# A change to a kernel

A Trainium2 kernel in Tile. Each change is traced through the code before it is run; then its result is given, and at the end why.

## The inputs

From the reference program:

~~~python
kernel_name = 'mk_xattn_ffn_d4_seqx_r8_9a5f14'
~~~

The reference program's inputs, by name, type and shape:

~~~text
x: float32 [32, 64, 256]
ctx_2048: float32 [32, 64, 256]
L0_xattn_gamma: float32 []
L0_ffn_gate_w: float32 [704, 256]
L0_ffn_up_w: float32 [704, 256]
L0_ffn_down_w: float32 [256, 704]
L0_ffn_gate_s: float32 [704]
L0_ffn_up_s: float32 [704]
L0_ffn_down_s: float32 [256]
L1_xattn_Wq: float32 [256, 256]
L1_xattn_bq: float32 [256]
L1_xattn_Wkv: float32 [256, 512]
L1_xattn_bkv: float32 [512]
L1_xattn_Wp: float32 [256, 256]
L1_xattn_bp: float32 [256]
L1_ffn_wq: float32 [256, 2048]
L1_ffn_bq: float32 [2048]
L1_ffn_wk: float32 [256, 2048]
L1_ffn_bk: float32 [2048]
L1_ffn_wv: float32 [256, 2048]
L1_ffn_bv: float32 [2048]
L1_ffn_wo: float32 [2048, 256]
L1_ffn_bo: float32 [256]
L1_ffn_ln1_w: float32 [256]
L1_ffn_ln1_b: float32 [256]
L1_ffn_ln2_w: float32 [256]
L1_ffn_ln2_b: float32 [256]
L1_ffn_w_gate: float32 [256, 4]
L1_ffn_we1: float32 [4, 256, 256]
L1_ffn_be1: float32 [4, 256]
L1_ffn_we2: float32 [4, 256, 256]
L1_ffn_be2: float32 [4, 256]
L2_xattn_w_in: float32 [192, 64]
L2_xattn_b_in: float32 [192]
L2_xattn_w_out: float32 [64, 64]
L2_xattn_b_out: float32 [64]
L2_xattn_w_ct: float32 [64, 64]
L2_xattn_b_ct: float32 [64]
L2_ffn_w1: float32 [1024, 256]
L2_ffn_g1: float32 [256]
L2_ffn_w2: float32 [1024, 256]
L2_ffn_g2: float32 [256]
L2_ffn_w3: float32 [256, 1024]
L2_ffn_g3: float32 [1024]
L3_ffn_gate_w: float32 [8, 256]
L3_ffn_w_gate: float32 [8, 256, 176]
L3_ffn_w_up: float32 [8, 256, 176]
L3_ffn_w_down: float32 [8, 176, 256]
L3_ffn_sw_gate: float32 [256, 352]
L3_ffn_sw_up: float32 [256, 352]
L3_ffn_sw_down: float32 [352, 256]
~~~

## The kernel

This version passes the check below. Parts that the changes do not touch are left out, as marked.

~~~python
from contextlib import ExitStack
import numpy as np
import concourse.bass as bass
import concourse.tile as tile
from concourse import mybir
from concourse._compat import with_exitstack
F32 = mybir.dt.float32
BF = mybir.dt.bfloat16
I16 = mybir.dt.int16
AF = mybir.ActivationFunctionType
ALU = mybir.AluOpType
AX = mybir.AxisListType
PSUM = bass.MemoryType.PSUM
P = 128
T = 2048
D = 256
NT = T // P
NG = 4
RND = 1.5 * 2.0**23
NEG = -1.0e30
# ... lines 21 to 24 left out
def tile_net(ctx: ExitStack, tc: tile.TileContext, a: dict, out: bass.AP):
    nc = tc.nc
    V, S, G, PE = nc.vector, nc.scalar, nc.gpsimd, nc.tensor
# ... lines 28 to 32 left out
    identb = const.tile([P, P], BF, name="identb")
    V.tensor_copy(identb, ident)
    rev = const.tile([P, 8], F32, name="rev")
    nc.sync.dma_start(rev, a["c_rev"])
    ones = const.tile([P, P], F32, name="ones")
    G.memset(ones, 1.0)
    mhalf = const.tile([P, 8], F32, name="mhalf")
    G.memset(mhalf, -0.5)
    xs = [const.tile([P, D], F32, name=f"x{i}") for i in range(NT)]
    cs = [const.tile([P, D], F32, name=f"c{i}") for i in range(NT)]
    def fetch(i):
        nc.sync.dma_start(xs[i], a["x"][i * P : (i + 1) * P, :])
        nc.sync.dma_start(cs[i], a["ctx_2048"][i * P : (i + 1) * P, :])
    AHEAD = 5
    for i in range(AHEAD if STAGES[0] == "A" else NT):
        fetch(i)
    beside = []
    pending = []
    def side_of(stage):
        return ("left", "right")[STAGES.index(stage) % 2]
    between = []
    shared = {}
    def ln_stats(pool, srcs, nm=""):
        n = len(srcs)
        mv = pool.tile([P, n, 2], F32, name=f"mv{nm}")
        for j, src in enumerate(srcs):
            st = pool.tile([P, 6], F32, name="bnst")
            V.bn_stats(st, src)
            V.bn_aggr(mv[:, j, :], st)
        ve = pool.tile([P, n], F32, name="ve")
        V.tensor_scalar(ve, mv[:, :, 1], 1e-5, None, ALU.add)
        rstd = pool.tile([P, n], F32, name=f"rstd{nm}")
        G.tensor_tensor(rstd, ve, mhalf[:, :n], ALU.pow)
        return mv, rstd
    def ln_apply(dst, src, mv, rstd, j):
        V.tensor_scalar(dst, src, mv[:, j, 0:1], rstd[:, j : j + 1], ALU.subtract, ALU.mult)
    def transpose_to(psum, src, tag, name):
        tp = psum.tile([P, 2, P], F32, tag=tag, name=name)
        for c in range(2):
            PE.transpose(tp[:, c, :], src[:, c * P : (c + 1) * P], ident)
        return tp
    def bcast_row(pool, src, n, name):
        t = pool.tile([P, n], F32, name=name)
        nc.sync.dma_start(t, src.partition_broadcast(P) if len(src.shape) == 1 else src.to_broadcast([P, n]))
        return t
    def load(pool, shape, src, name, eng=None):
        t = pool.tile(shape, F32, name=name)
        (eng or nc.sync).dma_start(t, src)
        return t
    def top2(pool, p, n, e):
        masks, vals, cur = [], [], p
        for k in range(2):
            m = pool.tile([P, n], F32, name=f"t2m{k}")
            V.tensor_reduce(m, cur, AX.X, ALU.max)
            key = pool.tile([P, n, e], F32, name=f"t2k{k}")
            V.tensor_tensor(key, cur, bc(m, 2, [P, n, e]), ALU.is_equal)
            V.tensor_tensor(key, key, bc(rev[:, :e], 1, [P, n, e]), ALU.mult)
            km = pool.tile([P, n], F32, name=f"t2km{k}")
            V.tensor_reduce(km, key, AX.X, ALU.max)
            s = pool.tile([P, n, e], F32, name=f"t2s{k}")
            V.tensor_tensor(s, key, bc(km, 2, [P, n, e]), ALU.is_equal)
            masks.append(s)
            vals.append(m)
            if k == 0:
                cur = pool.tile([P, n, e], F32, name="t2p")
                V.scalar_tensor_tensor(cur, s, -4.0, p, ALU.mult, ALU.add)
        return masks, vals
    def softmax_small(pool, logits, n, e):
        m = pool.tile([P, n], F32, name="smm")
        V.tensor_reduce(m, logits, AX.X, ALU.max)
        d = pool.tile([P, n, e], F32, name="smd")
        V.tensor_tensor(d, logits, bc(m, 2, [P, n, e]), ALU.subtract)
        S.activation(d, d, AF.Exp)
        s = pool.tile([P, n], F32, name="sms")
        V.tensor_reduce(s, d, AX.X, ALU.add)
        V.reciprocal(s, s)
        p = pool.tile([P, n, e], F32, name="smp")
        V.tensor_tensor(p, d, bc(s, 2, [P, n, e]), ALU.mult)
        return p
    def operand_buffers(pool, k, b):
        pair = {}
# ... lines 114 to 119 stand in the diff
        k["shift"], k["mask"] = [], []
        for r in range(2):
            sh = pool.tile([P, 4, 32], F32, name=f"shift{r}")
# ... lines 123 to 139 stand in the diff
            for lc in range(2):
                for q in range(4):
# ... lines 142 to 150 stand in the diff
            k["mask"].append(m)
        yield
    def values_of(vmo, lc):
        return vmo[:, lc].rearrange("p c (q z) -> p c q z", z=40)[:, :, :, 0:8]
    def stacked(pool, k, dram, src, kind, i):
        t3 = pool.tile([P, 3, D], BF, name=f"t3{kind}")
        r = pool.tile([P, D], F32, name=f"tr{kind}")
        G.tensor_copy(t3[:, 0, :], src)
        G.tensor_tensor(r, src, t3[:, 0, :], ALU.subtract)
        yield
        G.tensor_copy(t3[:, 1, :], r)
        G.tensor_tensor(t3[:, 2, :], r, t3[:, 1, :], ALU.subtract)
        d3 = dram.tile([P, 3, D], BF, name=f"d3{kind}")
        nc.sync.dma_start(d3, t3)
        return d3
    def stack_rows(k, d3, kind, i):
        st = k["st"][i % 4][kind]
        for a_ in range(3):
            for b_ in range(3):
                t = a_ if kind == "q" else b_
                m = 24 * a_ + 8 * b_
                nc.sync.dma_start(st[m : m + 8], d3[:, t, :].rearrange("(h d) c -> d h c", d=8))
    def stacks(pool, k, dram, q, kk, i):
        dq = yield from stacked(pool, k, dram, q, "q", i)
        yield
        dk = yield from stacked(pool, k, dram, kk, "k", i)
        stack_rows(k, dq, "q", i)
        yield
        stack_rows(k, dk, "k", i)
# ... lines 180 to 186 stand in the diff
            lo, hi = qr[qc]
            for hp in range(8):
                sc = psum.tile([P, 2, D], F32, tag="s1", name=f"s1_{i}_{qc}_{hp}", bufs=2)
                if band is not None:
                    PE.matmul(
                        sc[:, :, lo:hi], identb, band[:, qc, :, lo:hi], start=True, stop=False, skip_group_check=True,
# ... lines 193 to 199 stand in the diff
                yield
        tp = psum.tile([P, 2, P], F32, tag="tp", name=f"nmT_{i}")
# ... lines 202 to 226 stand in the diff
        S.activation(e[:, :, lo:hi], sc[:, :, lo:hi], AF.Exp, scale=scale)
        if band is not None:
            if lc == 0:
                parts = [((0, 64), 64, 1, -1), ((64, 192), 64 - 64, -1, 1)]
            else:
                parts = [((64, 192), 64 - 128 + 64, 1, -1), ((192, 256), 64 + 128 - 192, -1, 1)]
            for (s0, s1), base, step, chan in parts:
                G.affine_select(
                    e[:, :, s0:s1], e[:, :, s0:s1], [[0, 4], [step, s1 - s0]], ALU.is_ge, 0.0,
                    base=base, channel_multiplier=chan,
                )
        yield e
    def product_unit(o, vmo, e, band, u):
        q, lc = divmod(u, 2)
        lo, hi = banded(band)[lc]
        for c in range(4):
            PE.matmul(
                o[32 * c : 32 * c + 32, q // 2, lo:hi], vmo[:, lc, c, 32 * q : 32 * q + 32], e[:, c, lo:hi],
                start=u == 0, stop=q % 2 == 1 and lc == 1, skip_group_check=True,
            )
    def normalised(pool, psum, k, oc, i):
        den = psum.tile([P, D], F32, tag="tp", name=f"den_{i}")
        for r in range(2):
            PE.matmul(den, k["shift"][r], oc[:, r, :], start=r == 0, stop=r == 1)
        yield
        rd = pool.tile([P, D], F32, name="rd")
        for c in range(2):
            V.reciprocal(rd[:, c * P : (c + 1) * P], den[:, c * P : (c + 1) * P])
            yield
        num = pool.tile([P, D], F32, name="num")
        V.tensor_scalar(num, oc[:, 0, :], k["mask"][0], None, ALU.mult)
        V.scalar_tensor_tensor(num, oc[:, 1, :], k["mask"][1], num, ALU.mult, ALU.add)
        yield
# ... lines 260 to 305 stand in the diff
                if att:
                    es[att] = next(unit)
                if prod:
                    i, u = prod
                    if u == 0:
                        o[i] = psum.tile([P, 2, D], F32, tag="o", name=f"o_{i}", bufs=1)
# ... lines 312 to 318 stand in the diff
        return {"gamma": load(wp, [P, 1], a["L0_xattn_gamma"].to_broadcast([P, 1]), "gamma")}
    def run_A(w, side):
        with ExitStack() as es:
            cp = es.enter_context(tc.tile_pool(name="Ac", bufs=1, side=side))
            pool = es.enter_context(tc.tile_pool(name="Aw", bufs=2, side=side))
            dram = es.enter_context(tc.tile_pool(name="Ad", bufs=4, space=bass.MemoryType.DRAM))
            psum = es.enter_context(tc.tile_pool(name="Ap", bufs=1, space=PSUM))
            k = {}
            parts = attention_constants(cp, k)
            def prepare(i):
                if i < 4:
                    operand_buffers(cp, k, i)
                if i + AHEAD < NT:
                    fetch(i + AHEAD)
                if i == 3:
                    pending.pop()()
                ln = ln_stats(pool, [xs[i]])
                yield
                q = pool.tile([P, D], F32, name="q")
                ln_apply(q, xs[i], *ln, 0)
                yield
                yield
                yield
                yield from stacks(pool, k, dram, q, cs[i], i)
            def start(t):
                if t in (10, 12):
                    next(parts)
            def values(i):
                tp = transpose_to(psum, cs[i], "tp", f"cT_{i}")
                yield
                for lc in range(2):
                    V.tensor_copy(
                        values_of(k["vmo"][i % 2], lc), tp[:, lc, :].rearrange("p (c q d) -> p c q d", c=4, q=4)
                    )
                yield
            def finish(i, oc):
                rd = yield from normalised(pool, psum, k, oc, i)
                V.scalar_tensor_tensor(xs[i], rd, w["gamma"], xs[i], ALU.mult, ALU.add)
                yield
            attention_slots(pool, psum, k, None, SCALE8, prepare, values, finish, start)
    def load_B(wp):
        w = {}
        for nm in ("gate", "up"):
            w[nm] = load(wp, [P, 2, 704], a[f"L0_ffn_{nm}_w"].rearrange("(c p) n -> p c n", p=P), f"w{nm}")
            w[nm + "_s"] = load(wp, [P, 6], a[f"L0_ffn_{nm}_s"], f"s{nm}")
        dn = wp.tile([P, 6, D], F32, name="wdown")
        nc.sync.dma_start(dn[:, 0:5, :], a["L0_ffn_down_w"][0:640, :].rearrange("(c p) n -> p c n", p=P))
        nc.sync.dma_start(dn[0:64, 5, :], a["L0_ffn_down_w"][640:704, :])
        w["down"] = dn
        w["down_s"] = bcast_row(wp, a["L0_ffn_down_s"], D, "sdown")
        return w
    def run_B(w, side):
        with tc.tile_pool(name="Bw", bufs=2, side=side) as pool, tc.tile_pool(
            name="Bp", bufs=1, space=PSUM
        ) as psum:
            other, stats = beside.pop() if beside else (iter(()), iter(()))
            next(other, None)
            for g in range(NG):
                ids = range(4 * g, 4 * g + 4)
                xnT = norm_T(pool, psum, ids)
                hT = pool.tile([P, 6, 512], F32, name="hT")
                for ic in range(6):
                    m = P if ic < 5 else 64
                    gp = psum.tile([P, 512], F32, name="gp", bufs=2)
                    up = psum.tile([P, 512], F32, name="up", bufs=2)
                    for t, nm in ((gp, "gate"), (up, "up")):
                        for c in range(2):
                            PE.matmul(
                                t[:m], w[nm][:, c, ic * P : ic * P + m], xnT[:, c, :], start=c == 0, stop=c == 1
                            )
                    sg = pool.tile([P, 512], F32, name="sg")
                    S.activation(sg[:m], gp[:m], AF.Silu, scale=w["gate_s"][:m, ic : ic + 1])
                    V.scalar_tensor_tensor(
                        hT[:m, ic, :], up[:m], w["up_s"][:m, ic : ic + 1], sg[:m], ALU.mult, ALU.mult
                    )
                    next(other, None)
                for j, i in enumerate(ids):
                    op = psum.tile([P, D], F32, name="op")
                    for ic in range(6):
                        m = P if ic < 5 else 64
                        PE.matmul(
# ... lines 400 to 407 left out
    def norm_T(pool, psum, ids, src=None, wb=None, keep=None):
        src = xs if src is None else src
        mv, rstd = ln_stats(pool, [src[i] for i in ids])
        xnT = pool.tile([P, 2, 512], F32, name="xnT")
        for j, i in enumerate(ids):
            xn = pool.tile([P, D], F32, name="xn")
            ln_apply(xn, src[i], mv, rstd, j)
            if keep is not None:
# ... lines 416 to 418 left out
            if wb is None:
                S.copy(dst, tp)
            else:
                for c in range(2):
                    S.activation(
                        dst[:, c, :], tp[:, c, :], AF.Identity, bias=wb[1][:, c : c + 1], scale=wb[0][:, c : c + 1]
                    )
        return xnT
    def load_C(wp):
# ... lines 428 to 439 left out
        beside.append((keys_and_values(w), w["stats"]))
        return w
    def keys_and_values(w):
# ... lines 443 to 447 left out
        w["kT"] = kT = qkp.tile([P, 8, T], BF, name="kT")
        w["vz"] = vz = qkp.tile([P, NT, 4, 4, 64], BF, name="vz")
# ... lines 450 to 453 left out
        ) as pool, tc.tile_pool(name="C1p", bufs=1, space=PSUM) as psum:
            vall = vp.tile([P, NT, D], F32, name="vall")
            vm = vp.tile([P, D], F32, name="vmax")
            V.memset(vm, 0.0)
            for i in range(NT):
                tp = transpose_to(psum, cs[i], "kv", f"cT_{i}")
                cT = pool.tile([P, 2, P], F32, name="cT")
                S.copy(cT, tp)
# ... lines 462 to 473 left out
                V.tensor_scalar(kk, kk, RND, RND, ALU.add, ALU.subtract)
                G.tensor_tensor(k3, k3, bc(s, 2, [P, H, HD]), ALU.mult)
                kp = pool.tile([P, H, 4, HD], BF, name="kp")
                V.memset(kp[:, :, 3, :], 0.0)
                S.copy(kp[:, :, 0, :], k3)
                G.tensor_tensor(k3, k3, kp[:, :, 0, :], ALU.subtract)
                S.copy(kp[:, :, 1, :], k3)
                G.tensor_tensor(kp[:, :, 2, :], k3, kp[:, :, 1, :], ALU.subtract)
                tb = psum.tile([P, 8, P], BF, tag="tb", name=f"kTp_{i}")
                for hp in range(8):
                    PE.transpose(
                        tb[:, hp, :], kp[:, 2 * hp : 2 * hp + 2].rearrange("p h t d -> p (h t d)"), identb
# ... lines 486 to 506 left out
            for i in range(NT):
# ... lines 508 to 510 left out
            for b in range(4):
                V.tensor_scalar(
                    vz[:, :, :, b, 16 * b : 16 * b + 16], v5[:, :, :, b, :], RND, RND, ALU.add, ALU.subtract
# ... lines 514 to 530 left out
    def run_C(w, side):
        H, HD = 16, 16
        with ExitStack() as es:
# ... lines 534 to 536 left out
            es.enter_context(w["stack"])
# ... lines 538 to 540 left out
            qkp = es.enter_context(tc.tile_pool(name="Cqz", bufs=1, side=side))
            qz = [qkp.tile([P, H, P], BF, name=f"qz{b}") for b in range(2)]
# ... lines 543 to 550 left out
            ) as psum, tc.manual_schedule():
                sq, nsq, sums, av = {}, {}, {}, {}
                def queries(i):
# ... lines 554 to 560 left out
                    S.copy(xnT, tp)
                    yield
                    qp_ = psum.tile([P, D], F32, tag="tp", name=f"qps_{i}")
# ... lines 564 to 568 left out
                    S.copy(qq, qp_)
# ... lines 570 to 577 left out
                    qi = pool.tile([P, H, 4, HD], BF, name="qi")
                    G.tensor_scalar(qi, bc(q3, 2, [P, H, 4, HD]), -RND, 1.0, ALU.add, ALU.mult)
                    yield
                    tb = psum.tile([P, 8, P], BF, tag="tp", name=f"qTp_{i}")
                    for hp in range(8):
                        PE.transpose(
                            tb[:, hp, :], qi[:, 2 * hp : 2 * hp + 2].rearrange("p h t d -> p (h t d)"), identb
# ... lines 585 to 587 left out
                    for b in range(2):
                        S.copy(z[64 * b : 64 * b + 64, :, b, :], tb[64 * b : 64 * b + 64])
                        yield
                def output(i):
                    avs = pool.tile([P, 4, P], F32, name="avs")
                    S.copy(avs, av[i])
# ... lines 594 to 597 left out
                    tp = psum.tile([P, P], F32, tag="tp", name=f"rsT_{i}")
                    PE.transpose(tp[0:H, :], rs, ident)
                    rsT = small.tile([H, P], F32, name="rsT")
                    S.copy(rsT, tp[0:H, :])
                    yield
                    rb = psum.tile([P, 4, P], F32, tag="tp", name=f"rb_{i}")
# ... lines 604 to 609 left out
                    S.copy(rbs, rb)
# ... lines 611 to 613 left out
                    op = psum.tile([P, D], F32, tag="tp", name=f"op_{i}")
# ... lines 615 to 618 left out
                    S.copy(ops, op)
# ... lines 620 to 622 left out
                def scores(n, part):
                    i, h = divmod(n, H)
                    sc = psum.tile([P, 1024], F32, tag="sc", name=f"sc{part}_{n}", bufs=3)
                    for k0 in range(0, 1024, 512):
                        PE.matmul(
                            sc[:, k0 : k0 + 512], qz[i % 2][:, h, :],
                            kT[:, h // 2, 1024 * part + k0 : 1024 * part + k0 + 512], start=True, stop=True,
                        )
                    scs[n, part] = sc
                def product(n, eT):
# ... lines 633 to 635 left out
                    for kt in range(NT):
                        r0 = 64 * (kt % 2)
                        PE.matmul(
                            av[i][r0 : r0 + 64, h // 4, :], vz[:, kt, h // 4, h % 4, :], eT[:, kt, :],
                            start=h == 0 and kt < 2, stop=h == H - 1 and kt >= NT - 2, skip_group_check=True,
# ... lines 641 to 643 left out
                N = NT * H
                LAG = 4
                scs, mxs, es_, eis, eTs = {}, {}, {}, {}, {}
                qs = out_ = iter(())
                def moved(n, part):
                    if part == 0:
                        es_[n] = ep.tile([P, T], F32, name="e", bufs=3)
                        mxs[n] = ep.tile([P, 2], F32, name="mx", bufs=3)
                    e, mx = es_[n][:, 1024 * part : 1024 * part + 1024], mxs[n]
                    V.tensor_scalar(
                        e, scs.pop((n, part)), 1.0, mx[:, 0:1] if part else LOWEST, ALU.mult, ALU.max,
                        accum_out=mx[:, part : part + 1],
# ... lines 656 to 661 left out
                for n in range(N + LAG):
                    i, h = divmod(n, H)
                    if h == 0 and i + 1 < NT:
                        qs = queries(i + 1)
                    if n < N:
# ... lines 667 to 674 left out
                        S.activation(
                            ei, es_.pop(n), AF.Exp, bias=nb, scale=sq[i][:, h : h + 1],
# ... lines 677 to 682 left out
                    if n - 1 in eis:
                        eb = ep.tile([P, T], BF, name="eb", bufs=3)
                        G.tensor_copy(eb, eis.pop(n - 1))
                        eTs[n - 1] = ep.tile([P, NT, P], BF, name="eT", bufs=4)
# ... lines 687 to 693 left out
                    if h in (0, 2, 3, 4, 5, 6, 9, 10, 11):
                        next(qs, None)
# ... lines 696 to 710 left out
    def run_D(w, side):
        with tc.tile_pool(name="Dh", bufs=1, side=side) as hpool:
# ... lines 713 to 715 left out
            hs = [hpool.tile([P, D], F32, name=f"h{i}") for i in range(NT)]
            run_D_attention(w, side, hs)
            run_D_moe(w, side, hs)
    def run_D_attention(w, side, hs):
        scale = 1.0 / float(np.sqrt(128.0))
        NU = 64
        with ExitStack() as es:
            tpool = es.enter_context(tc.tile_pool(name="Dt", bufs=1, side=side))
            wpool = es.enter_context(tc.tile_pool(name="Dws", bufs=2, side=side))
            pool = es.enter_context(tc.tile_pool(name="Dw", bufs=2, side=side))
            psum = es.enter_context(tc.tile_pool(name="Dp", bufs=1, space=PSUM))
            hnT = [tpool.tile([P, 2, 512], F32, name=f"hnT{g}") for g in range(NG)]
            causal = tpool.tile([P, 4, P], BF, name="causalb")
            V.tensor_copy(causal, bc(w["causal"], 1, [P, 4, P]))
            def inputs(g):
# ... lines 731 to 735 left out
                for j, i in enumerate(ids):
# ... lines 737 to 740 left out
                    for c in range(2):
                        S.activation(
                            hnT[g][:, c, j * P : (j + 1) * P], tp[:, c, :], AF.Identity,
                            bias=w["ln1_b"][:, c : c + 1], scale=w["ln1_w"][:, c : c + 1],
# ... lines 745 to 755 left out
            def values(b, j):
# ... lines 757 to 763 left out
                S.copy(vs[b][:, j, :], vp)
            def projections(u):
                b, hh = divmod(u, 4)
                hg, g = divmod(b, NG)
                h = 4 * hg + hh
                _, wq, wk, _ = weights_of(hg)
                qks[u] = []
                for nm, wt, bias in (("q", wq, w["bq"]), ("k", wk, w["bk"])):
                    pp = psum.tile([P, 512], F32, tag="qk", name=f"pp{nm}", bufs=3)
                    for c in range(2):
                        PE.matmul(pp, wt[:, c, hh * P : (hh + 1) * P], hnT[g][:, c, :], start=c == 0, stop=c == 1)
# ... lines 775 to 783 left out
                    qks[u].append(t1)
            def scores(u):
# ... lines 786 to 791 left out
                mx = pool.tile([P, 4], F32, name="mx")
                V.tensor_reduce(mx, sp, AX.X, ALU.max)
                s = pool.tile([P, 4, P], F32, name="s", bufs=3)
                V.tensor_tensor(s, sp, bc(mx, 2, [P, 4, P]), ALU.subtract)
                S.activation(s, s, AF.Exp, scale=scale)
# ... lines 797 to 801 left out
            def transposed(u):
                s = ss.pop(u)
                tp = psum.tile([P, 4, P], F32, tag="tp", name="sTp")
# ... lines 805 to 807 left out
                S.copy(pTs[u], tp)
            def product(u):
                b, hh = divmod(u, 4)
                h = 4 * (b // NG) + hh
                pT = pTs.pop(u)
                op = psum.tile([P, 512], F32, tag="op", name="op")
                for j in range(4):
                    PE.matmul(
                        op[:, j * P : (j + 1) * P], vs[b][:, j, hh * P : (hh + 1) * P], pT[:, j, :],
                        start=True, stop=True,
                    )
                if hh == 0:
                    oTs[b] = pool.tile([P, 4, 512], F32, name="oT")
                S.activation(oTs[b][:, hh, :], op, AF.Identity, bias=w["bvT"][:, h : h + 1])
            def output(b, j):
# ... lines 823 to 826 left out
                for hh in range(4):
                    PE.matmul(yp, oTs[b][:, hh, j * P : (j + 1) * P], wo[:, hh, :], start=hh == 0, stop=hh == 3)
# ... lines 829 to 833 left out
            for u in range(NU + 8):
                b, hh = divmod(u, 4)
# ... lines 836 to 841 left out
                if b >= 2:
                    output(b - 2, hh)
                if u < NU:
# ... lines 845 to 847 left out
                    if b + 1 < NU // 4:
                        values(b + 1, hh)
    def run_D_moe(w, side, hs):
# ... lines 851 to 854 left out
        ) as psum:
# ... lines 856 to 869 left out
            for g in range(NG):
                ids = range(4 * g, 4 * g + 4)
                hT = norm_T(pool, psum, ids, src=hs, wb=(w["ln2_w"], w["ln2_b"]))
                gp = psum.tile([P, 4, 4], F32, tag="tp", name="gpl")
# ... lines 874 to 881 left out
                V.tensor_tensor(e2, m2, m1, ALU.subtract)
# ... lines 883 to 891 left out
                tp = psum.tile([P, 4, P], F32, tag="tp", name="dcombT")
# ... lines 893 to 895 left out
                S.copy(combT, tp[0:4].rearrange("e j t -> e (j t)"))
# ... lines 897 to 921 left out
    def load_E(wp):
        w = {}
        w["band"] = load(wp, [P, 2, D], a["c_band"], "band")
# ... lines 925 to 937 left out
        between.append(lambda psum: first_of_E(w, psum))
        return w
    EARLY = 2
    def first_of_E(w, psum):
# ... lines 942 to 948 left out
        w["bandb"] = cp.tile([P, 2, 2, D], BF, name="bandb")
        V.tensor_copy(w["bandb"], bc(w["band"], 2, [P, 2, 2, D]))
# ... lines 951 to 958 left out
    def operands_of_E(w, pool, psum, i):
# ... lines 960 to 965 left out
        for t, nm in ((0, "q"), (1, "k")):
            pp = psum.tile([P, D], F32, tag="tp", name=f"{nm}p_{i}")
# ... lines 968 to 970 left out
            fs.append(f)
            yield
        yield from stacks(pool, w["k"], w["dram"], fs[0], fs[1], i)
    def run_E(w, side):
        bd = w["bd"]
        with ExitStack() as es:
# ... lines 977 to 980 left out
            es.enter_context(w["cstack"])
            pool = es.enter_context(tc.tile_pool(name="Ew", bufs=2, side=side))
            psum = es.enter_context(tc.tile_pool(name="Ep", bufs=1, space=PSUM))
            k, band, st = w["k"], w["bandb"], w["normed"]
            def prepare(i):
                yield from operands_of_E(w, pool, psum, i)
            def values(i):
                xn = st[i]
                vp = psum.tile([P, 2, P], F32, tag="tp", name=f"vp_{i}")
                for lc in range(2):
                    PE.matmul(vp[:, lc, :], xn[:, lc * P : (lc + 1) * P], bd[:, 2, :], start=True, stop=True)
                yield
                for lc in range(2):
                    V.tensor_tensor(
                        values_of(k["vmo"][i % 2], lc), vp[:, lc, :].rearrange("p (c q d) -> p c q d", c=4, q=4),
# ... lines 996 to 1001 left out
                o2 = psum.tile([P, D], F32, tag="tp", name=f"o2_{i}")
# ... lines 1003 to 1008 left out
                o3 = psum.tile([P, D], F32, tag="tp", name=f"o3_{i}")
# ... lines 1010 to 1013 left out
            attention_slots(pool, psum, k, band, SCALE8, prepare, values, finish, early=EARLY)
    def reserve_F():
        fq = ctx.enter_context(tc.tile_pool(name="Fq", bufs=1, side="left"))
        shared["tern"] = [fq.tile([P, 2048], BF, name=f"tern{k}") for k in range(3)]
        shared["atanh"] = fq.tile([P, 3], F32, name="watanh")
        shared["ternary"] = ternary
    def ternary(side, psum):
        at, tern = shared["atanh"], shared["tern"]
        with tc.tile_pool(name="Fraw", bufs=1, side=side) as tpool, tc.tile_pool(name="Fth", bufs=2, side=side) as pool:
            sw = tpool.tile([P, 3], F32, name="wscale")
            for k in range(3):
                raw = tpool.tile([P, 2048], F32, name="fw")
                src = a[f"L2_ffn_w{k + 1}"].rearrange("(c p) n -> p c n", p=P)
                nc.sync.dma_start(raw.rearrange("p (c n) -> p c n", n=src.shape[2]), src)
# ... lines 1028 to 1030 left out
                tot = psum.tile([P, 1], F32, tag="tp", name="wtot")
# ... lines 1032 to 1036 left out
                for hf in range(2):
                    part_ = slice(hf * 1024, (hf + 1) * 1024)
                    th = pool.tile([P, 1024], I16, name="th")
                    S.activation(th, raw[:, part_], AF.Tanh, scale=rw)
# ... lines 1041 to 1043 left out
            S.activation(a2, sw, AF.Ln, bias=1.0, scale=-1.0)
            V.tensor_tensor(at, at, a2, ALU.subtract)
# ... lines 1046 to 1053 left out
    def run_F(w, side):
# ... lines 1055 to 1058 left out
        at = shared["atanh"]
# ... lines 1060 to 1062 left out
        ) as pool, tc.tile_pool(name="Fp", bufs=1, space=PSUM) as psum, tc.manual_schedule():
# ... lines 1064 to 1067 left out
            st = [{} for _ in range(NT)]
# ... lines 1069 to 1078 left out
            def scales(am, s, at_, n, nm):
                V.tensor_scalar(am, am, s, 1e-4, ALU.mult, ALU.max)
                sc = pool.tile([P, n], F32, name=f"sc{nm}")
                V.reciprocal(sc, am)
                V.tensor_scalar(sc, sc, s, 127.0, ALU.mult, ALU.mult)
                dq = pool.tile([P, n], F32, name=f"dq{nm}", bufs=4)
                V.tensor_tensor(dq, am, at_, ALU.mult)
                return sc, dq
            def first_sizes(i):
                d = st[i]
                xk = pool.tile([P, 2, D], F32, name="xk")
                for k, gain in enumerate((w["g1"], w["g2"])):
                    V.scalar_tensor_tensor(xk[:, k, :], xs[i], d["mv"][:, 0:1], gain, ALU.subtract, ALU.mult)
                am = pool.tile([P, 2], F32, name="am")
                V.tensor_reduce(am, xk, AX.X, ALU.max, apply_absolute_value=True)
                sc, d["dq"] = scales(am, d["s"], at[:, 0:2], 2, "a")
                d["xk"], d["sc"] = xk, sc
            def first_rounding(i):
                d = st[i]
                xq = d["xq"] = pool.tile([P, 2, D], F32, name="xq")
                for k in range(2):
                    S.activation(xq[:, k, :], d["xk"][:, k, :], AF.Identity, bias=up, scale=d["sc"][:, k : k + 1])
            def first_transposes(i):
                d = st[i]
                tp = d["tp"] = psum.tile([P, 2, 2, P], F32, name="xqT")
# ... lines 1104 to 1106 left out
            def first_copy(i):
                d = st[i]
                d["xT"] = pool.tile([P, 2, 2, P], BF, name="xT")
# ... lines 1110 to 1120 left out
            def gates(i):
                d = st[i]
                d["sl"] = pool.tile([P, 2, 512], F32, name="sl")
                for nh in range(2):
                    S.activation(d["sl"][:, nh, :], d["l"][0][:, nh, :], AF.Silu, scale=d["dq"][:, 0:1])
# ... lines 1126 to 1148 left out
            def second_rounding(i):
# ... lines 1150 to 1152 left out
                sc, d["dqb"] = scales(am, d["rr"], at[:, 2:3], 1, "b")
                d["hq"] = pool.tile([P, 1024], F32, name="hq")
                V.tensor_scalar(d["hq"], d["xr"], sc, RND, ALU.mult, ALU.add)
# ... lines 1156 to 1160 left out
            def second_copy(i):
                d = st[i]
                d["hT"] = pool.tile([P, 8, P], BF, name="hT")
# ... lines 1164 to 1175 left out
            for t in range(NT + 6):
# ... lines 1177 to 1180 left out
                ):
                    if 0 <= t - lag < NT:
# ... lines 1183 to 1185 left out
    def run_G(w, side):
        with tc.tile_pool(name="Gw", bufs=2, side=side) as pool, tc.tile_pool(
            name="Gp", bufs=2, space=PSUM
        ) as psum:
            for g in range(NG):
                ids = range(4 * g, 4 * g + 4)
                mv, rstd = ln_stats(pool, [xs[i] for i in ids])
                for j, i in enumerate(ids):
# ... lines 1194 to 1199 left out
                    for b in range(2):
# ... lines 1201 to 1207 left out
                        S.activation(sg, sp, AF.Sigmoid, scale=0.125)
                        sgs.append(sg)
# ... lines 1210 to 1235 left out
    def run_H(w, side):
        with ExitStack() as es:
            cp = es.enter_context(tc.tile_pool(name="Hc", bufs=1, side=side))
            pool = es.enter_context(tc.tile_pool(name="Hw", bufs=2, side=side))
            psum = es.enter_context(tc.tile_pool(name="Hp", bufs=1, space=PSUM))
            owner = cp.tile([96, 1408], BF, name="owner")
            G.memset(owner, 1.0)
            for t in range(3):
                rows = owner[32 * t : 32 * t + 32]
                G.affine_select(rows, rows, [[1, 1408]], ALU.is_ge, 0.0, base=0, channel_multiplier=-176)
                G.affine_select(rows, rows, [[-1, 1408]], ALU.is_ge, 0.0, base=175, channel_multiplier=176)
            shares = []
            for b in range(2):
                t = cp.tile([96, 512], BF, name=f"share{b}")
                V.memset(t, 0.0)
                shares.append(t)
            def routed(g):
                ids = range(4 * g, 4 * g + 4)
                xnT = norm_T(pool, psum, ids)
                gp = psum.tile([P, 4, 8], F32, tag="tp", name="hgp")
# ... lines 1256 to 1260 left out
                sc = softmax_small(pool, gp, 4, 8)
                (s1, s2), _ = top2(pool, sc, 4, 8)
                V.tensor_tensor(s1, s1, s2, ALU.add)
                comb = pool.tile([P, 4, 8], F32, name="comb")
                V.tensor_tensor(comb, sc, s1, ALU.mult)
                tp = psum.tile([P, 4, P], F32, tag="tp", name="combT")
                for j in range(4):
                    PE.transpose(tp[0:8, j, :], comb[:, j, :], ident)
                src = tp[0:8].rearrange("e j t -> e (j t)")
                sh = shares[g % 2]
                r = pool.tile([8, 512], F32, name="shr")
                t = pool.tile([8, 512], BF, name="sht")
                S.copy(sh[0:8], src)
                V.tensor_tensor(r, src, sh[0:8], ALU.subtract)
                G.tensor_copy(t, r)
                G.tensor_copy(sh[32:40], t)
                G.tensor_tensor(sh[64:72], r, t, ALU.subtract)
# ... lines 1278 to 1290 left out
            for g in range(NG):
                xnT, sh = nxt
                outs = None
                for ch in range(14):
# ... lines 1295 to 1297 left out
                    for nm in ("gate", "up"):
# ... lines 1299 to 1301 left out
                        ps.append(pp)
# ... lines 1303 to 1305 left out
                    if late is not None:
# ... lines 1307 to 1321 left out
    def weights(k):
        side = side_of(STAGES[k])
        es = ExitStack()
        if STAGES[k : k + 2] == "EF" or (STAGES[k] == "F" and "tern" not in shared):
            reserve_F()
        wp = es.enter_context(tc.tile_pool(name=f"W{STAGES[k]}", bufs=1, side=side))
        return es, loads[STAGES[k]](wp), side
    cur = weights(0)
    for k, s in enumerate(STAGES):
        nxt = []
        def prefetch(k=k):
            nxt.append(weights(k + 1) if k + 1 < len(STAGES) else None)
        if s == "A":
            pending.append(prefetch)
# ... lines 1336 to 1340 left out
    for i in range(NT):
        nc.sync.dma_start(out[i * P : (i + 1) * P, :], xs[i])
def _constants():
# ... lines 1344 to 1351 left out
    band = np.where(np.abs(q - np.arange(D)[None, None, :]) <= 64, 0.0, NEG).astype(f)
    same = (p[:, None] // 64) == (p[None, :] // 64)
# ... lines 1354 to 1360 left out
    return dict(
        c_ident=ident, c_rowmask=rowmask, c_colmask=colmask, c_sel=sel, c_rev=rev, c_band=band,
# ... lines 1363 to 1395 left out
def kernel(**inputs):
# ... lines 1397 to 1400 left out
    for name, v in _laid_out(inputs).items():
        arrays[f"in_{name}"] = v
        aps[name] = nc.dram_tensor(f"in_{name}", v.shape, mybir.dt.from_np(v.dtype), kind="ExternalInput").ap()
    out = nc.dram_tensor("out", (T, D), F32, kind="ExternalOutput").ap()
# ... lines 1405 to 1408 left out
~~~

## The check

Each version is built for the chip and then run in the instruction-level simulator with its race detector on. The run must end, and the outputs must be finite and agree with the reference within bounds. A version can fail by a data race, a semaphore race, a deadlock, NaN or inf, wrong values, a read of memory that it has not written, or a refusal by the build. The simulator fills memory that was never written with NaN and refuses most reads of bytes that still belong to an earlier tile. Tile gives a tile its slot at its first write; tiles of one tag take their slots in the order in which the code first writes them, while other ready work may be reordered; a deadlock over slots is found when the kernel is built. The race detector takes semaphore waits and drains, with what follows from them, as order. Queue order serves between TensorE's matmuls and transposes, except in the row-tile case below; on another engine it does not order a compute instruction's write after an earlier compute instruction's read, whatever the distance. It also counts as data races, when nothing orders them, two engines on one PSUM bank and 32-partition quadrant, reads included; two matmuls from different row tiles of one tiling mode into one bank and quadrant; and two Pool instructions in which different Q7 cores both read or both write the same 16 partitions, the cores being counted from each operand's start partition. A wait on an engine's compute instruction covers its earlier compute instructions. Most reads of SBUF or PSUM bytes last written under another tensor's name are refused, padding included.

## Change 1, to the kernel above

~~~diff
--- before.py
+++ after.py
@@ -114,6 +114,7 @@
         for kind in "qk":
             pair[kind] = pool.tile([P, 16, D], BF, name=f"st{kind}{b}")
             V.memset(pair[kind][64:P], 0.0)
+        V.memset(pair["k"][96:99], 1.0)
         k.setdefault("st", []).append(pair)
     def attention_constants(pool, k):
         i3 = ident.rearrange("p (c m) -> p c m", m=32)
@@ -123,17 +124,8 @@
             G.memset(sh, 0.0)
             G.tensor_copy(sh[:, :, 16 * r : 16 * r + 16], i3[:, :, 16 - 16 * r : 32 - 16 * r])
             k["shift"].append(sh.rearrange("p c m -> p (c m)"))
-        sel3 = pool.tile([P, 16, P], BF, name="sel3")
-        V.memset(sel3[0:96], 1.0)
-        V.memset(sel3[96:P], 0.0)
-        for t in range(3):
-            G.affine_select(
-                sel3[32 * t : 32 * t + 32], sel3[32 * t : 32 * t + 32], [[-1, 16], [0, P]], ALU.is_equal, 0.0,
-                base=0, channel_multiplier=1,
-            )
-        k["sel3"] = sel3
-        yield
-        k["vmo"], k["nm3"] = [], []
+        yield
+        k["vmo"] = []
         for b in range(2):
             vmo = pool.tile([P, 2, 4, 160], F32, name=f"vmo{b}")
             V.memset(vmo, 0.0)
@@ -142,9 +134,6 @@
                     o = 32 * q + (8 * q + 16) % 32
                     V.memset(vmo[:, lc, :, o : o + 8], 1.0)
             k["vmo"].append(vmo)
-            nm3 = pool.tile([P, D], BF, name=f"nm3{b}")
-            V.memset(nm3, 0.0)
-            k["nm3"].append(nm3)
         for r in range(2):
             m = pool.tile([P, 1], F32, name=f"mask{r}")
             V.tensor_reduce(m, k["shift"][1 - r], AX.X, ALU.add)
@@ -180,7 +169,7 @@
         yield
     def banded(band):
         return [(0, 192), (64, 256)] if band is not None else [(0, D), (0, D)]
-    def score_maxima(pool, psum, k, qs, ks, band, i, nms):
+    def score_maxima(pool, psum, k, qs, ks, band, i):
         qr = banded(band)
         negm = pool.tile([P, 2, 16], F32, name="negm")
         for qc in range(2):
@@ -193,7 +182,7 @@
                     )
                 for hh in range(2):
                     PE.matmul(
-                        sc[:, hh, lo:hi], qs[:, 2 * hp + hh, qc * P : (qc + 1) * P], ks[:, 2 * hp + hh, lo:hi],
+                        sc[:, hh, lo:hi], qs[0:96, 2 * hp + hh, qc * P : (qc + 1) * P], ks[0:96, 2 * hp + hh, lo:hi],
                         start=band is None, stop=True, skip_group_check=band is not None,
                     )
                 V.tensor_reduce(negm[:, qc, 2 * hp : 2 * hp + 2], sc[:, :, lo:hi], AX.X, ALU.max, negate=True)
@@ -202,25 +191,24 @@
         for qc in range(2):
             PE.transpose(tp[0:16, qc, :], negm[:, qc, :], ident)
         src = tp[0:16].rearrange("h c t -> h (c t)")
-        nm3 = k["nm3"][i % 2]
-        S.copy(nm3[0:16], src)
+        nm3 = pool.tile([16, 3, D], BF, name="nm3")
+        S.copy(nm3[:, 0, :], src)
         yield
         r = pool.tile([16, D], F32, name="nmr")
-        t = pool.tile([16, D], BF, name="nmt")
-        V.tensor_tensor(r, src, nm3[0:16], ALU.subtract)
-        G.tensor_copy(t, r)
-        G.tensor_copy(nm3[32:48], t)
-        G.tensor_tensor(nm3[64:80], r, t, ALU.subtract)
-        nms[i] = nm3
-        yield
-    def attend_unit(pool, psum, k, qs, ks, nm3, band, scale, i, u):
+        V.tensor_tensor(r, src, nm3[:, 0, :], ALU.subtract)
+        G.tensor_copy(nm3[:, 1, :], r)
+        G.tensor_tensor(nm3[:, 2, :], r, nm3[:, 1, :], ALU.subtract)
+        yield
+        for t in range(3):
+            nc.scalar.dma_start(qs[96 + t : 97 + t], nm3[:, t, :])
+        yield
+    def attend_unit(pool, psum, k, qs, ks, band, scale, i, u):
         q, lc = divmod(u, 2)
         lo, hi = banded(band)[lc]
         sc = psum.tile([P, 4, D], F32, tag="s2", name=f"s2_{i}_{u}", bufs=2)
         for c in range(4):
             h = 4 * c + q
-            PE.matmul(sc[:, c, lo:hi], ks[:, h, lc * P : (lc + 1) * P], qs[:, h, lo:hi], start=True, stop=False)
-            PE.matmul(sc[:, c, lo:hi], k["sel3"][:, h, :], nm3[:, lo:hi], start=False, stop=True)
+            PE.matmul(sc[:, c, lo:hi], ks[:, h, lc * P : (lc + 1) * P], qs[:, h, lo:hi], start=True, stop=True)
             if c == 1:
                 yield
         e = pool.tile([P, 4, D], F32, name="e", bufs=4)
@@ -260,46 +248,46 @@
         V.tensor_tensor(rd, num, rd, ALU.mult)
         return rd
     def attention_slots(pool, psum, k, band, scale, prepare, values, finish, start=None, early=0):
-        es, o, nms, gens = {}, {}, {}, {}
+        es, o, gens = {}, {}, {}
         def advance(g):
             if g is not None:
                 next(g, None)
         def operands(i):
             return k["st"][i % 4]["q"], k["st"][i % 4]["k"]
         with tc.manual_schedule():
-            for t in range(8 * early - 2, 8 * NT + 47):
+            for t in range(8 * early - 2, 8 * NT + 48):
                 def tile_at(offset):
                     i, r = divmod(t - offset, 8)
                     return i if r == 0 and 0 <= i < NT else None
                 def within(offset):
                     i, r = divmod(t - offset, 8)
                     return (i, r) if 0 <= i < NT else None
-                prod, att, mx = within(30), within(28), within(16)
+                prod, att, mx = within(31), within(29), within(16)
                 if start is not None:
                     start(t)
-                if (i := tile_at(38)) is not None:
+                if (i := tile_at(39)) is not None:
                     oc = pool.tile([P, 2, D], F32, name="oc")
                     S.copy(oc, o.pop(i))
                     gens["f", i] = finish(i, oc)
                 if (i := tile_at(-2)) is not None:
                     gens["p", i] = prepare(i)
                 if (i := tile_at(16)) is not None:
-                    gens["m", i] = score_maxima(pool, psum, k, *operands(i), band, i, nms)
-                if (i := tile_at(21)) is not None:
+                    gens["m", i] = score_maxima(pool, psum, k, *operands(i), band, i)
+                if (i := tile_at(22)) is not None:
                     gens["v", i] = values(i)
                     advance(gens["v", i])
-                for kind, offset in (("m", 26), ("f", 39), ("m", 25), ("p", 2), ("p", 3), ("f", 44), ("f", 46)):
+                for kind, offset in (("m", 27), ("m", 26), ("f", 40), ("m", 25), ("p", 2), ("p", 3), ("f", 45), ("f", 47)):
                     if (i := tile_at(offset)) is not None:
                         advance(gens.get((kind, i)))
                 if att:
                     i, u = att
-                    unit = attend_unit(pool, psum, k, *operands(i), nms[i], band, scale, i, u)
+                    unit = attend_unit(pool, psum, k, *operands(i), band, scale, i, u)
                     advance(unit)
                 if mx:
                     advance(gens["m", mx[0]])
                 for kind, offset in (
-                    ("f", 39), ("f", 40), ("p", -2), ("p", 1), ("f", 42), ("p", 4), ("f", 43), ("p", 5),
-                    ("f", 45), ("p", 6), ("f", 46), ("p", 7), ("p", 9),
+                    ("f", 40), ("f", 41), ("p", -2), ("p", 1), ("f", 43), ("p", 4), ("f", 44), ("p", 5),
+                    ("f", 46), ("p", 6), ("f", 47), ("p", 7), ("p", 9),
                 ):
                     if (i := tile_at(offset)) is not None:
                         advance(gens.get((kind, i)))
@@ -312,7 +300,7 @@
                     product_unit(o[i], k["vmo"][i % 2], es.pop(prod), band, u)
                 if mx:
                     advance(gens["m", mx[0]])
-                if (i := tile_at(21)) is not None:
+                if (i := tile_at(22)) is not None:
                     advance(gens["v", i])
     SCALE8 = 1.0 / float(np.sqrt(np.float32(8.0)))
     def load_A(wp):
~~~

### Trace

1. The diff, hunk by hunk.
- `operand_buffers`: adds `V.memset(pair["k"][96:99], 1.0)` on the bf16 `[P, 16, D]` k operand, four pairs.
- `attention_constants`: drops `sel3`, its selects and the two persistent `nm3` tiles. The `yield` stays.
- `score_maxima`: loses `nms`, and the matmul operands become `qs[0:96]` and `ks[0:96]`.
- The tail of `score_maxima`: `nm3` becomes a pool tile `[16, 3, D]`, with a new `yield` and three ACT-queue DMAs into `qs[96 + t : 97 + t]`.
- `attend_unit`: one K=128 matmul replaces two.
- `attention_slots`: att 28→29, prod 30→31, every `f` offset +1, `oc` 38→39, `v` 21→22. `m` gains 27 and keeps 25 and 26. `p` is unchanged. The range grows by one.

2. Operand rows. `stack_rows` writes rows m..m+7 with m = 24a+8b, at most 64, so the products take rows 0..71. The memset of `[64:P]` zeroes 72..127 before DMA rows overwrite 64..71. The k side then gets ones in 96..98, on VectorE, in a range starting at 96. The q side has zeros there until the DMAs. Rows 99..127 remain zero on both sides. Every row of the K=128 product has been written under its own name.

3. Meaning. Row 96+t of q at `[h, query]` receives `nm3[h, t, query]`, and k holds 1. Attend thus adds the three bf16 parts of the negative maximum for each head and query, which is what `sel3` selected. From tile 4 on, q rows 96..98 hold tile i-4's maxima while `score_maxima` runs. Could they leak in? `qs[0:96]` and `ks[0:96]` exclude them. Each attend output region now has its single matmul with `start=True, stop=True`, so no later part is expected.

4. New DMAs. The source is 16 partitions × 256 and the destination 1 partition × 16 × 256: 4096 bf16 elements each, in the same order. The destination view carries an extra leading dimension of 1. Whether the builder requires equal shapes is not shown, and the Trainium skill does not say. Both sides are SBUF and bf16, so no cast arises on an ACT-issued DMA. GpSimd writes parts 1 and 2 of `nm3` on partitions 0..15, one Q7 core's share. Semaphores between producers and DMAs are Tile's.

5. Does the handover come in time? `m` is created at 8i+16 and advanced twice in each of eight slots, 16 advances for the 16 yields of the `qc`/`hp` loops. The 17th advance is at 8i+25 (transposes, copy), the 18th at 8i+26 (splits), the 19th at 8i+27 (DMAs). Attend starts at 8i+29, after the DMAs in program order. Q buffer i%4 is next loaded for tile i+4, whose late `p` steps are at about 8i+41. Attend i ends at 8i+36. That closes.

6. `vmo`. `values(i)` copies at the end of slot 8i+22. Product i-2 runs 8i+15..8i+22 and is issued before that last advance. The write follows the last read in issue order, as with 21 and 30 before.

7. PSUM in stage A, pool `Ap` with `bufs=1`: `s1` takes 2 banks, `s2` two buffers of 4 KiB so 4 banks, `o` 1, `tp` 1. That makes 8 banks, so `tp` has exactly one slot. Its users are `cT`, `nmT` and `den`. Since `f` and `v` moved by one while `m` 25/26 stayed, the intervals modulo 8 need recounting.

8. The `tp` intervals before the change.
- `den`: written at `("f", 39)` in the first list, slot 7. The two reciprocals follow at the 39 and 40 advances of the second list, so the last read is in slot 0.
- `nmT`: written at `("m", 25)`, slot 1, last read by `V.tensor_tensor(r, src, ...)` at 26, slot 2.
- `cT`: slot 5 only.

The three are disjoint.

9. The same after the change.
- `cT`: slot 6 only.
- `nmT`: slot 1 (first list) to slot 2 (first list), unchanged.
- `den`: written at `("f", 40)` in the first list, slot 0. The first reciprocal is at `("f", 40)` of the second list, slot 0. The second is at `("f", 41)` of the second list, slot 1.

Does `den` now outlast the first write of `nmT`? Take t=41. `tile_at(25)` gives i=2 and `tile_at(41)` gives i=0, both in range. The first list runs `("m", 25)`, which issues `PE.transpose(tp[0:16, qc, :], ...)` into `nmT_2`. Only after att and mx does the second list run `("f", 41)` and issue `V.reciprocal(rd[:, P:2P], den[:, P:2P])` for tile 0.

10. Could a different yield count save it? `finish` in A goes straight into `normalised`: advance 1 stops after the `den` matmuls, advance 2 after the c=0 reciprocal, advance 3 after c=1. Creation at 39 does not advance it. Advance 3 is therefore at 41, and the overlap stands.

11. Consequence. `nmT_2` needs `den_0`'s slot, which is released only after the c=1 reciprocal. Under `tc.manual_schedule()` the code's order is kept. On TensorE, behind the `nmT_2` transposes, stand attend's matmuls and tile 3's score matmuls. On VectorE the `tensor_reduce` of those scores (`if mx:`, mx = (3, 1) at t=41) stands before the reciprocal. The cycle is: transpose waits for slot, slot for reciprocal, reciprocal behind reduce, reduce for a matmul behind the transpose. The Trainium skill, on TensorE, keeps MATMULs in program order, and its PSUM page calls VectorE's queue strict FIFO. Nothing in the queues breaks the cycle.

12. Remaining places. `oc` at 39 copies `o` after product i's last unit at 8i+38, and before product i+1's unit 0 at 8i+39 in the same slot, so the single `o` slot is fine. The last `f` advance is at 8·15+47=167, and the range end 176 excluded covers it. The four `e` buffers hold a lag of two units.

13. Weighing. The arithmetic, the rows and the order of the new DMAs hold. The `tp` overlap first arises at t=41 in stage A on the written order, and does not depend on timing. The unequal DMA shape is only a possible refusal. The forecast is a deadlock over the single `tp` slot, found at the build.

Verdict before the run: it deadlocks (chance of passing: 10 in 100).

### Result

The version deadlocked.

~~~text
DeadlockException: Deadlock detected!
Tile nmT_2_801 (needed by I-802, InstMatmult from kernel.py::192) is waiting for a slot of tag 'tp' of pool 'Ap' (bufs=1); all of that tag's slots are held by den_0_776.
If the tiles on a line above must be live at the same time, raise bufs= for their tag or give some of them another tag.
  line 1393, in kernel: with tile.TileContext(nc) as tc:
~~~

## Why change 1 failed

Another version passed the same check. Against the failing version:

~~~diff
--- before.py
+++ after.py
@@ -255,17 +255,17 @@
         def operands(i):
             return k["st"][i % 4]["q"], k["st"][i % 4]["k"]
         with tc.manual_schedule():
-            for t in range(8 * early - 2, 8 * NT + 48):
+            for t in range(8 * early - 2, 8 * NT + 47):
                 def tile_at(offset):
                     i, r = divmod(t - offset, 8)
                     return i if r == 0 and 0 <= i < NT else None
                 def within(offset):
                     i, r = divmod(t - offset, 8)
                     return (i, r) if 0 <= i < NT else None
-                prod, att, mx = within(31), within(29), within(16)
+                prod, att, mx = within(30), within(28), within(16)
                 if start is not None:
                     start(t)
-                if (i := tile_at(39)) is not None:
+                if (i := tile_at(38)) is not None:
                     oc = pool.tile([P, 2, D], F32, name="oc")
                     S.copy(oc, o.pop(i))
                     gens["f", i] = finish(i, oc)
@@ -273,10 +273,10 @@
                     gens["p", i] = prepare(i)
                 if (i := tile_at(16)) is not None:
                     gens["m", i] = score_maxima(pool, psum, k, *operands(i), band, i)
-                if (i := tile_at(22)) is not None:
+                if (i := tile_at(21)) is not None:
                     gens["v", i] = values(i)
                     advance(gens["v", i])
-                for kind, offset in (("m", 27), ("m", 26), ("f", 40), ("m", 25), ("p", 2), ("p", 3), ("f", 45), ("f", 47)):
+                for kind, offset in (("m", 26), ("m", 25), ("f", 39), ("m", 24), ("p", 2), ("p", 3), ("f", 44), ("f", 46)):
                     if (i := tile_at(offset)) is not None:
                         advance(gens.get((kind, i)))
                 if att:
@@ -286,8 +286,8 @@
                 if mx:
                     advance(gens["m", mx[0]])
                 for kind, offset in (
-                    ("f", 40), ("f", 41), ("p", -2), ("p", 1), ("f", 43), ("p", 4), ("f", 44), ("p", 5),
-                    ("f", 46), ("p", 6), ("f", 47), ("p", 7), ("p", 9),
+                    ("f", 39), ("p", -2), ("p", 1), ("f", 42), ("p", 4), ("f", 43), ("p", 5),
+                    ("f", 45), ("p", 6), ("f", 46), ("p", 7), ("p", 9),
                 ):
                     if (i := tile_at(offset)) is not None:
                         advance(gens.get((kind, i)))
@@ -300,8 +300,9 @@
                     product_unit(o[i], k["vmo"][i % 2], es.pop(prod), band, u)
                 if mx:
                     advance(gens["m", mx[0]])
-                if (i := tile_at(22)) is not None:
-                    advance(gens["v", i])
+                for kind, offset in (("f", 39), ("v", 21)):
+                    if (i := tile_at(offset)) is not None:
+                        advance(gens[kind, i])
     SCALE8 = 1.0 / float(np.sqrt(np.float32(8.0)))
     def load_A(wp):
         return {"gamma": load(wp, [P, 1], a["L0_xattn_gamma"].to_broadcast([P, 1]), "gamma")}
~~~

The rule comes from the message: tag `tp` of pool `Ap` has `bufs=1`, so its tiles cannot be live together. The change moved the `finish` steps one slot later but left `("m", 25)`, where `nmT` is first written.

At t=40, `("f", 40)` in the first list writes `den_0`, and in the second list issues its first reciprocal. The second waits for `("f", 41)` in the second list. At t=41, `("m", 25)` in the first list already issues the transposes into `nmT_2`. Between them, `if mx:` issues two of tile 3's score matmuls on TensorE and their `tensor_reduce` on VectorE. The likely cycle is: transposes wait for the slot, the slot for the reciprocal, the reciprocal behind the reduce, the reduce for a matmul behind the transposes. The message names only `nmT_2` and `den_0`.

Before the change the second reciprocal fell at `("f", 40)`, slot 0 modulo 8, ahead of `nmT` in slot 1.

The repair returns creation to 38, drops `("f", 41)`, and adds a third `("f", 39)` advance at the slot's end. All `den` accesses now lie in slot 7; `nmT` runs from `("m", 24)` to `("m", 25)`, slots 0 to 1, and `cT` is back in slot 5. The lifetimes are disjoint, so this is a cure.

On a chip. The build stops while the instructions are being ordered, so no program exists and nothing reaches a chip.

The trace in hindsight. The forecast was right. Steps 9 to 11 decided it, naming t=41, `nmT_2`, `den_0` and the queued reduce between them; the message confirms the two tiles and the single slot.

Step 5 is false where it says "Q buffer i%4 is next loaded for tile i+4, whose late `p` steps are at about 8i+41". Counting the yields, the q rows are loaded at `("p", 7)`, which is 8i+39, and the k rows at `("p", 9)`, 8i+41. Attend i still ends at 8i+36, so the step's conclusion holds.

Step 4 left the unequal DMA shapes open, and step 13 called them a possible refusal. The passing version keeps those DMAs, so the check accepts them. The ordering in step 11 rests on a reading of `tc.manual_schedule()`, whose working is not printed.

To carry over. When generator steps in a hand-ordered slot schedule are moved, recount for every user of a `bufs=1` tag the first write and last read modulo the period, including the order of advances within one slot. Where one tile's last read is issued after the next tile's first write, look for work between them that ties the two engines' queues into a cycle.
